# A change to a kernel

A Trainium2 kernel in Tile for eight cores. Each change is traced through the code before it is run; then its result is given, and at the end why.

## The inputs

From the reference program:

~~~python
kernel_name = 'mk_flamingo_gated_d2_seqx_r8_d9e3c0'
~~~

The reference program's inputs, by name, type and shape, before any split over the cores:

~~~text
x: bfloat16 [4, 256, 128]
ctx_1024: bfloat16 [4, 256, 128]
g_xattn: bfloat16 [2]
g_ffn: bfloat16 [2]
L0_xattn_W_q: bfloat16 [128, 128]
L0_xattn_W_k: bfloat16 [128, 128]
L0_xattn_W_v: bfloat16 [128, 128]
L0_xattn_b_v: bfloat16 [128]
L0_xattn_W_o: bfloat16 [128, 128]
L0_xattn_b_o: bfloat16 [128]
L0_ffn_A: bfloat16 [6, 100, 16]
L0_ffn_B: bfloat16 [6, 16, 128]
L0_ffn_w_gate: bfloat16 [128, 6]
L0_ffn_wt_w: bfloat16 [128, 128]
L0_ffn_wt_b: bfloat16 [128]
L0_ffn_wd_w: bfloat16 [128, 128]
L0_ffn_wd_b: bfloat16 [128]
L0_ffn_scale: bfloat16 [1]
L1_xattn_Wq: bfloat16 [128, 512]
L1_xattn_Wk: bfloat16 [128, 512]
L1_xattn_Wv: bfloat16 [128, 512]
L1_xattn_Wo: bfloat16 [512, 128]
L1_xattn_bo: bfloat16 [128]
L1_ffn_W1: bfloat16 [8, 128, 512]
L1_ffn_b1: bfloat16 [8, 512]
L1_ffn_W2: bfloat16 [8, 512, 128]
L1_ffn_b2: bfloat16 [8, 128]
L1_ffn_Wr: bfloat16 [128, 8]
L1_ffn_br: bfloat16 [8]
L1_ffn_gamma: bfloat16 [128]
L1_ffn_beta: bfloat16 [128]
~~~

## The kernel

This version passes the check below.

~~~python
import numpy as np
import ml_dtypes
import concourse.tile as tile
import concourse.bass as bass
from concourse import mybir
from concourse.libnrt import (
    PhysicalAddress,
    get_dma_mask_from_physical,
    logical_to_physical_core_id,
)
F32 = mybir.dt.float32
BF16 = mybir.dt.bfloat16
U32 = mybir.dt.uint32
I32 = mybir.dt.int32
U8 = mybir.dt.uint8
ACT = mybir.ActivationFunctionType
ALU = mybir.AluOpType
AX = mybir.AxisListType
ET = mybir.EngineType
NEG = -1.0e30
LOGEPS = float(np.log(np.finfo(np.float32).eps))
EXPZERO = -87.33654
SUM_LO, SUM_HI = 1.0e-30, 1.0e30
WARM0 = 5
NOK = 128 * (25 + 25 + 1)
def input_shard_spec():
    return {
        "x": (("core_a", "core_b"), None, None),
        "ctx_1024": (("core_a", "core_b"), None, None),
    }
def _consts():
    bf = ml_dtypes.bfloat16
    m = np.full((128, 2, 256), NEG, np.float32)
    key = np.arange(128)[:, None]
    for h in range(2):
        row = 2 * np.arange(128)[None, :] + h
        for kb in range(2):
            kk = key + 128 * kb
            keep = (kk < row) | ((row == 0) & (kk == 0))
            m[:, h, kb * 128:(kb + 1) * 128][keep] = 0.0
    f = np.zeros((128, 24), np.float32)
    for p in range(128):
        f[p, (p % 32) // 8] = 1.0
    f[:, 4] = 1.0
    f[1:, 14] = 1.0
    f[:, 5] = 1e-5
    f[:, 6] = -30.0
    f[:, 8:14] = np.arange(6)[None, :]
    for p in range(96):
        f[p, 16 + p // 16] = 1.0
    return m.astype(bf), f
def kernel(tc, ins, outs):
    nc = tc.nc
    out = outs[0]
    msk_np, f_np = _consts()
    msk_d = nc.inline_tensor(msk_np, name="msk_tab")
    f32c_d = nc.inline_tensor(f_np, name="f32c_tab")
    sp, act, pool = nc.sync, nc.scalar, nc.gpsimd
    ve, pe = nc.vector, nc.tensor
    with (
        tc.tile_pool(name="w", bufs=1) as W,
        tc.tile_pool(name="wk", bufs=2) as K,
        tc.tile_pool(name="psS", bufs=4, space=bass.MemoryType.PSUM) as PS,
        tc.tile_pool(name="psC", bufs=2, space=bass.MemoryType.PSUM) as PC,
        tc.tile_pool(name="psP", bufs=2, space=bass.MemoryType.PSUM) as PP,
        tc.manual_schedule(engines={ET.PE, ET.Activation, ET.DVE, ET.Pool}),
    ):
        def wt(shape, dt, name):
            return W.tile(shape, dt, name=name)
        def load(name, shape, ap, eng, dt=BF16):
            t = wt(shape, dt, "t_" + name)
            eng.dma_start(out=t[:], in_=ap)
            return t
        eps = wt([128, 1], F32, "eps")
        ve.memset(eps[:], 1e-5)
        eps_t = eps[:]
        warm = wt([128, 512], BF16, "warm")
        ve.memset(warm[:], 0.0)
        cst = wt([128, 256], BF16, "cst")
        ones = cst[:, 128:256]
        ident = cst[:, 0:128]
        pool.memset(ones, 1.0)
        pool.affine_select(ident, ones, pattern=[[1, 128]], compare_op=ALU.is_equal, fill=0.0, base=0, channel_multiplier=-1)
        negid = wt([128, 128], BF16, "negid")
        ve.tensor_scalar(negid[:], ident, NEG, None, ALU.mult)
        cen = wt([128, 128], BF16, "cen")
        ve.tensor_scalar(cen[:], ident, -1.0 / 128.0, None, ALU.add)
        xall = load("xall", [128, 2, 128], ins["x"][0].rearrange("(p s) d -> p s d", s=2), sp)
        act.preload_act_table_set("natural_log_exp_and_others")
        ctx = load("ctx", [128, 2, 128], ins["ctx_1024"][0].rearrange("(t p) d -> p t d", p=128), act)
        wk0 = load("wk0", [128, 128], ins["L0_xattn_W_k"][:, :], sp)
        mall = load("mall", [128, 2, 256], msk_d[:, :, :], sp)
        wq0 = load("wq0", [128, 128], ins["L0_xattn_W_q"][:, :], sp)
        fc = load("fc", [128, 24], f32c_d[:, :], sp, F32)
        warm_ps = PC.tile([128, 512], F32, name="warm_ps", tag="c")
        def warmup(n, cols=512):
            for _ in range(n):
                pe.matmul(warm_ps[:, 0:cols], warm[:, 0:128], warm[:, 0:cols], start=True, stop=True)
        def fill(t, n, cols=512):
            for _ in range(n):
                pe.matmul(t[:, 0:cols], warm[:, 0:128], warm[:, 0:cols], start=True, stop=True)
        pid_ve = nc.vector.partition_id()
        h_ve = nc.vector.snap(pid_ve % 2)
        pair_ve = nc.vector.snap(pid_ve // 2)
        warmup(WARM0)
        pid_pe = nc.tensor.partition_id()
        h_pe = nc.tensor.snap(pid_pe % 2)
        warmup(1, 128)
        wv0 = load("wv0", [128, 128], ins["L0_xattn_W_v"][:, :], sp)
        gx = load("gx", [128, 2], ins["g_xattn"][:].unsqueeze(0).to_broadcast([128, 2]), pool)
        gf = load("gf", [128, 2], ins["g_ffn"][:].unsqueeze(0).to_broadcast([128, 2]), pool)
        fA = load("fA", [100, 6, 16], ins["L0_ffn_A"].rearrange("e l r -> l e r"), sp)
        fB = load("fB", [96, 128], ins["L0_ffn_B"].rearrange("e r c -> (e r) c"), sp)
        wdw = load("wdw", [128, 128], ins["L0_ffn_wd_w"][:, :], sp)
        wtw = load("wtw", [128, 128], ins["L0_ffn_wt_w"][:, :], sp)
        wo0 = load("wo0", [128, 128], ins["L0_xattn_W_o"][:, :], sp)
        wg = load("wg", [128, 6], ins["L0_ffn_w_gate"][:, :], sp)
        wk1 = load("wk1", [128, 512], ins["L1_xattn_Wk"][:, :], sp)
        wq1 = load("wq1", [128, 512], ins["L1_xattn_Wq"][:, :], sp)
        wv1 = load("wv1", [128, 512], ins["L1_xattn_Wv"][:, :], sp)
        wo1 = wt([128, 2, 2, 128], BF16, "t_wo1")
        wo1_d = ins["L1_xattn_Wo"].rearrange("(a t b p) d -> t p a b d", a=2, t=2, b=2)
        for t in range(2):
            for a in range(2):
                sp.dma_start(out=wo1[64 * t:64 * t + 64, a], in_=wo1_d[t, :, a])
        w1 = load("w1", [128, 8, 512], ins["L1_ffn_W1"].rearrange("e d f -> d e f"), sp)
        w2 = load("w2", [128, 32, 128], ins["L1_ffn_W2"].rearrange("e (k p) d -> p (e k) d", p=128), sp)
        b1 = load("b1", [4, 8, 128], ins["L1_ffn_b1"].rearrange("e (k f) -> k e f", k=4), sp)
        bdm = fc[0:96, 16:22]
        fsc = load("fsc", [128, 1], ins["L0_ffn_scale"][:].unsqueeze(0).to_broadcast([128, 1]), pool)
        bv0 = load("bv0", [128, 1], ins["L0_xattn_b_v"][:].unsqueeze(1), pool)
        bo0 = load("bo0", [1, 128], ins["L0_xattn_b_o"][:].unsqueeze(0), pool)
        wtb = load("wtb", [128, 1], ins["L0_ffn_wt_b"][:].unsqueeze(1), pool)
        wdb = load("wdb", [1, 128], ins["L0_ffn_wd_b"][:].unsqueeze(0), pool)
        iot = wt([128, 6], U32, "iot")
        V9 = wt([128, 2, 16, 9], BF16, "V9")
        pool.memset(V9[:], 1.0)
        PBt = []
        for g in range(4):
            pb = wt([128, 4, 128], BF16, f"pB{g}")
            pool.memset(pb[:, :, 0:64], 0.0)
            PBt.append(pb)
        bo1 = load("bo1", [128, 128], ins["L1_xattn_bo"][:].unsqueeze(0).to_broadcast([128, 128]), pool)
        wr = load("wr", [128, 8], ins["L1_ffn_Wr"][:, :], pool)
        br = load("br", [1, 8], ins["L1_ffn_br"][:].unsqueeze(0), pool)
        b2 = load("b2", [1, 1024], ins["L1_ffn_b2"].rearrange("e f -> (e f)").unsqueeze(0), pool)
        gam = load("gam", [128, 128], ins["L1_ffn_gamma"][:].unsqueeze(0).to_broadcast([128, 128]), pool)
        bet = load("bet", [128, 128], ins["L1_ffn_beta"][:].unsqueeze(0).to_broadcast([128, 128]), pool)
        lgs = wt([128, 8], F32, "lgs")
        pool.memset(lgs[:], -3.0e38)
        VW = wt([100, 6, 129], BF16, "VW")
        pool.memset(VW[:], 1.0)
        tg = wt([128, 4], F32, "tg")
        fs2 = wt([128, 1], F32, "fs2")
        bo0s = wt([1, 128], BF16, "bo0s")
        wdbs = wt([1, 128], BF16, "wdbs")
        V3 = wt([128, 2, 8, 65], BF16, "V3")
        wo1s = wt([128, 4, 128], BF16, "wo1s")
        bo1s = wt([128, 128], F32, "bo1s")
        oh4 = wt([4, 4, 128], BF16, "oh4")
        every = wt([1, 8, 8], F32, "every")
        gat = wt([128, 4, 2, 128], BF16, "gat")
        wrf = wt([128, 8], F32, "wrf")
        gamf = wt([128, 128], F32, "gamf")
        betf = wt([128, 128], F32, "betf")
        brf = wt([1, 8], F32, "brf")
        onef = wt([1, 128], F32, "onef")
        def pool_after_tg():
            pool.tensor_copy(iot[:], fc[:, 8:14])
            ve.tensor_tensor(fs2[:], fsc[:], tg[:, 2:3], ALU.mult)
            ve.tensor_scalar(bo0s[:], bo0[:], tg[0:1, 0:1], None, ALU.mult)
            ve.tensor_scalar(wdbs[:], wdb[:], fs2[0:1, :], None, ALU.mult)
            pool.memset(V3[:, :, :, 64:65], 1.0)
            pool.memset(gat[:], 0.0)
            pool.tensor_scalar(wo1s[:], wo1[:].rearrange("p a b d -> p (a b) d"), tg[:, 1:2], None, ALU.mult)
        bo1r = wt([1, 128], BF16, "bo1r")
        def pool_mid():
            pool.tensor_scalar(bo1r[:], bo1[0:1, :], tg[0:1, 1:2], None, ALU.mult)
            pool.tensor_scalar(bo1s[:], bo1[:], tg[:, 1:2], None, ALU.mult)
            pool.memset(oh4[:], 1.0)
            pool.affine_select(oh4[:], oh4[:], pattern=[[1, 4], [0, 128]], compare_op=ALU.is_equal, fill=0.0, base=0, channel_multiplier=-1)
            pool.memset(onef[:], 1.0)
        def pool_late():
            pool.tensor_scalar(brf[:], br[:], 0.5, None, ALU.mult)
            pool.tensor_scalar(gamf[:], gam[:], tg[:, 3:4], None, ALU.mult)
            pool.tensor_scalar(betf[:], bet[:], tg[:, 3:4], None, ALU.mult)
        def cc_ps(name, shape=(128, 512), dt=F32):
            return PC.tile(list(shape), dt, name=name, tag="c")
        def pp_ps(name, shape=(128, 512), dt=F32):
            return PP.tile(list(shape), dt, name=name, tag="p")
        def s_ps(name, shape=(128, 512)):
            return PS.tile(list(shape), F32, name=name, tag="s")
        def ln_stats(src, name, hook=None):
            st = K.tile([128, 6], F32, name="st_" + name, tag="st")
            mv = W.tile([128, 2], F32, name="mv_" + name)
            rs = W.tile([128, 1], F32, name="rs_" + name)
            ve.bn_stats(st[:], src)
            ve.bn_aggr(mv[:], st[:])
            act.activation(rs[:], mv[:, 1:2], ACT.Ln, bias=eps_t, scale=1.0)
            act.activation(rs[:], rs[:], ACT.Exp, scale=-0.5)
            if hook:
                hook()
            return mv, rs
        def layernorm(src, name, hook=None):
            mv, rs = ln_stats(src, name, hook)
            xn = K.tile([128, 128], BF16, name="xn_" + name, tag="xn")
            ve.tensor_scalar(xn[:], src, mv[:, 0:1], rs[:], ALU.subtract, ALU.mult)
            return xn, mv, rs
        def to_T(src, name):
            pt = cc_ps("pT_" + name, (128, 128), BF16)
            pe.transpose(pt[:], src, ident)
            t = W.tile([128, 128], BF16, name="T_" + name)
            ve.tensor_copy(t[:], pt[:])
            return t
        def mm_rb(rsb, name):
            rb = cc_ps("rb_" + name)
            pe.matmul(rb[:, 0:128], rsb[:].to_broadcast([128, 128]), ident, start=True, stop=True)
            return rb[:, 0:128]
        sc1 = 1.0 / float(np.sqrt(8.0))
        sc2 = float(128.0 ** -0.5)
        sc3 = 0.125
        chk = wt([128, 25], F32, "chk")
        okc = wt([128, 3], BF16, "okc")
        ctxT_ps = cc_ps("ctxT_ps", (128, 2, 128), BF16)
        for t in range(2):
            pe.transpose(ctxT_ps[:, t, :], ctx[:, t, :], ident)
        xsl = xall[:, bass.ds(h_ve, 1), :].rearrange("p s d -> p (s d)")
        xn1, _, _ = layernorm(xsl, "s1")
        ctxT = wt([128, 256], BF16, "ctxT")
        act.copy(ctxT[:], ctxT_ps[:].rearrange("p t k -> p (t k)"))
        warmup(1, 384)
        xT = to_T(xn1[:], "s1")
        mh = mall[:, bass.ds(h_pe, 1), :]
        mk0 = mh[:, :, 0:64].to_broadcast([128, 4, 64])
        mk1 = mh[:, :, 192:256].to_broadcast([128, 4, 64])
        sA = [s_ps(f"sA{g}", (128, 4, 128)) for g in range(4)]
        def maskA(g):
            pe.matmul(sA[g][:, :, 0:64], ident, mk0, start=True, stop=False, skip_group_check=True)
        kT_ps = pp_ps("kT_ps")
        kT = wt([128, 256], BF16, "kT")
        q4 = wt([128, 4, 128], BF16, "q4")
        pe.matmul(kT_ps[:, 0:256], wk0[:], ctxT[:], start=True, stop=True)
        act.copy(kT[:], kT_ps[:, 0:256])
        maskA(0)
        q_ps = [cc_ps("q_ps0"), pp_ps("q_ps1")]
        for i in range(2):
            pe.matmul(q_ps[i][:, 0:128], wq0[:], xT[:], start=True, stop=True)
        for v in range(2):
            act.activation(q4[:, 2 * v, :], q_ps[0][:, 0:128], ACT.Copy, scale=fc[:, 2 * v:2 * v + 1])
            ve.tensor_scalar(q4[:, 2 * v + 1, :], q_ps[1][:, 0:128], fc[:, 2 * v + 1:2 * v + 2], None, ALU.mult)
        act.activation(tg[:, 0:2], gx[:], ACT.Exp, scale=2.0)
        act.activation(tg[:, 2:4], gf[:], ACT.Exp, scale=2.0)
        for g in range(1, 4):
            maskA(g)
        PA = [wt([128, 4, 128], BF16, f"pA{g}") for g in range(4)]
        for v in range(0, 4, 2):
            for g in range(4):
                r = slice(32 * g, 32 * g + 32)
                pe.matmul(sA[g][:, v:v + 2, :], kT[r, 0:128], q4[r, v:v + 2, :], start=False, stop=True, skip_group_check=True)
        for g in range(4):
            act.activation(PA[g][:], sA[g][:], ACT.Exp, scale=sc1)
        v_ps = pp_ps("v_ps")
        for kb in range(2):
            pe.matmul(v_ps[:, kb * 128:(kb + 1) * 128], ctxT[:, kb * 128:(kb + 1) * 128], wv0[:], start=True, stop=True)
        ve.tensor_copy(V9[:, :, :, 0:8], v_ps[:, 0:256].rearrange("p (k h d) -> p k h d", k=2, h=16))
        xo = wt([128, 128], BF16, "xo")
        ve.tensor_copy(xo[:], xsl)
        ve.tensor_scalar(tg[:], tg[:], 1.0, None, ALU.add)
        ve.reciprocal(tg[:], tg[:])
        ve.tensor_scalar(tg[:], tg[:], -2.0, 1.0, ALU.mult, ALU.add)
        pool_after_tg()
        wgc = wt([128, 6], F32, "wgc")
        aT_ps = pp_ps("aT_ps", (96, 100), BF16)
        pe.transpose(aT_ps[:], fA[:].rearrange("l e r -> l (e r)"), ident[0:100, 0:100])
        aTd = wt([96, 6, 100], BF16, "aTd")
        wdT_ps = cc_ps("wdT_ps", (128, 128), BF16)
        pe.transpose(wdT_ps[:], wdw[:], ident)
        po_ps1 = cc_ps("po")
        fill(po_ps1, 2)
        wdTs = wt([128, 128], BF16, "wdTs")
        wo0s = wt([128, 128], BF16, "wo0s")
        kT3 = wt([128, 4, 256], BF16, "kT3")
        wqT = wt([128, 4, 128], BF16, "wqT")
        G = wt([128, 8, 256], BF16, "G")
        TOK = wt([128, 6, 100], BF16, "TOK")
        ww = wt([128, 128], BF16, "ww")
        AC, VC = act.copy, ve.tensor_copy
        def mm_T(wsrc, c2, nm, alloc=pp_ps):
            k_ps = alloc(f"{nm}{c2}")
            for ci in range(2):
                c = 2 * c2 + ci
                pe.matmul(k_ps[:, ci * 256:(ci + 1) * 256], wsrc[:, c * 128:(c + 1) * 128], ctxT[:], start=True, stop=True)
            return k_ps
        def ev_T(dst, c2, k_ps, ev):
            ev(dst[:, 2 * c2:2 * c2 + 2, :], k_ps[:].rearrange("p (c k) -> p c k", c=2))
        def pc_T(dst, wsrc, c2, nm, ev):
            ev_T(dst, c2, mm_T(wsrc, c2, nm), ev)
        def mm_wqT():
            wqT_ps = pp_ps("wqT_ps", (128, 4, 128))
            for c in range(4):
                pe.matmul(wqT_ps[:, c, :], wq1[:, c * 128:(c + 1) * 128], cen[:], start=True, stop=True)
            return wqT_ps
        def ev_wqT(hf, wqT_ps):
            ve.tensor_copy(wqT[:, 2 * hf:2 * hf + 2], wqT_ps[:, 2 * hf:2 * hf + 2])
        def mm_TOK(hf):
            tk_ps = pp_ps(f"tk_ps{hf}")
            pe.matmul(tk_ps[:, 0:300], fB[:], aTd[:, hf * 3:hf * 3 + 3, :], start=True, stop=True)
            return tk_ps
        def ev_TOK(hf, tk_ps):
            act.copy(TOK[:, hf * 3:hf * 3 + 3, :], tk_ps[:, 0:300].rearrange("p (e l) -> p e l", e=3))
        def mm_VW(hf, vw_ps, es=range(3)):
            for e3 in es:
                e = hf * 3 + e3
                pe.matmul(vw_ps[:, e3, :], TOK[:, e, :], ww[:], start=(e3 == 0), stop=False, skip_group_check=True)
                pe.matmul(vw_ps[:, e3, :], wtb[:].to_broadcast([128, 100]), wdTs[:], start=False, stop=True, skip_group_check=True)
        def ev_VW(hf, vw_ps):
            act.activation(VW[:, hf * 3:hf * 3 + 3, 0:128], vw_ps[:], ACT.Copy, scale=fc[0:100, 14:15])
        def mm_G(i, alloc=pp_ps):
            g_ps = alloc(f"g_ps{i}")
            r = slice(64 * (i % 2), 64 * (i % 2) + 64)
            for ci in range(2):
                c = 2 * (i // 2) + ci
                pe.matmul(g_ps[:, ci * 256:(ci + 1) * 256], wqT[r, c, :], kT3[r, c, :], start=True, stop=True)
            return g_ps
        def ev_G(c, g_ps, ev):
            ev(G[:, 2 * c:2 * c + 2, :], g_ps[:].rearrange("p (t k) -> p t k", t=2))
        def mm_V(kb):
            v_ps = s_ps(f"v3_ps{kb}")
            pe.matmul(v_ps[:], ctxT[:, kb * 128:(kb + 1) * 128], wv1[:], start=True, stop=True)
            return v_ps
        def ev_V(kb, v_ps, ev):
            ev(V3[:, kb, :, 0:64], v_ps[:].rearrange("p (h d) -> p h d", h=8))
        po1 = po_ps1[:, 0:144].rearrange("p (h d) -> p h d", h=16)
        def pv(P, kb, gs):
            for g in gs:
                for v in range(4):
                    h = 4 * g + v
                    pe.matmul(po1[:, h, :], P[g][:, v, :], V9[:, kb, h, :], start=(kb == 0 and h == 0), stop=(kb == 1), skip_group_check=True)
        for g in range(4):
            t = s_ps(f"sB{g}", (128, 4, 64))
            r = slice(32 * g, 32 * g + 32)
            pe.matmul(t[:], ident, mk1, start=True, stop=False, skip_group_check=True)
            pe.matmul(t[:], kT[r, 128:256], q4[r, :, 64:128], start=False, stop=True, skip_group_check=True)
            act.activation(PBt[g][:, :, 64:128], t[:], ACT.Exp, scale=sc1)
            if g == 1:
                pv(PA, 0, (0, 1))
            if g == 2:
                ve.tensor_scalar(wdTs[:], wdT_ps[:], fs2[:], None, ALU.mult)
                ve.tensor_scalar(wo0s[:], wo0[:], tg[:, 0:1], None, ALU.mult)
                ve.tensor_tensor(aTd[:], aT_ps[:].unsqueeze(1).to_broadcast([96, 6, 100]), bdm.unsqueeze(2).to_broadcast([96, 6, 100]), ALU.mult)
        pv(PA, 0, (2,))
        ww_ps = s_ps("ww_ps")
        pe.matmul(ww_ps[:, 0:128], wtw[:], wdTs[:], start=True, stop=True)
        pe.matmul(ww_ps[:, 128:134], cen[:], wg[:], start=True, stop=True, skip_group_check=True)
        ve.tensor_copy(wgc[:], ww_ps[:, 128:134])
        pv(PA, 0, (3,))
        pv(PBt, 1, range(4))
        act.copy(ww[:], ww_ps[:, 0:128])
        for hf in range(2):
            ev_TOK(hf, mm_TOK(hf))
        k30 = mm_T(wk1, 0, "k3_ps", cc_ps)
        ev_T(kT3, 0, k30, AC)
        vws = [s_ps(f"vw_ps{hf}", (128, 3, 128))[0:100] for hf in range(2)]
        def s1_tail(po, z):
            fast = not z
            rec = K.tile([128, 16], F32, name="rec1" + z)[:] if z else chk[:, 0:16]
            ve.reciprocal(rec, po[:, :, 8])
            at = K.tile([128, 16, 8], BF16, name="at1" + z)
            ve.tensor_tensor(at[:], po[:, :, 0:8], rec.unsqueeze(2).to_broadcast([128, 16, 8]), ALU.mult)
            w_ps = s_ps("w_ps" + z)
            x1T_ps = s_ps("x1T_ps" + z)
            pt = cc_ps("pT_at1" + z, (128, 128), BF16)
            pe.matmul(w_ps[:, 0:128], ident, xo[:], start=True, stop=False)
            pe.matmul(w_ps[:, 0:128], ones[0:1, :], bo0s[:], start=False, stop=False)
            pe.transpose(pt[:], at[:].rearrange("p h d -> p (h d)"), ident)
            pe.matmul(x1T_ps[:, 0:128], xo[:], ident, start=True, stop=False)
            pe.matmul(x1T_ps[:, 0:128], bo0s[:], ones[0:1, :], start=False, stop=False)
            if fast:
                vws.append(mm_wqT())
            atT = W.tile([128, 128], BF16, name="T_at1" + z)
            ve.tensor_scalar(atT[:], pt[:], bv0[:], None, ALU.add)
            pe.matmul(w_ps[:, 0:128], atT[:], wo0s[:], start=False, stop=True)
            pe.matmul(x1T_ps[:, 0:128], wo0s[:], atT[:], start=False, stop=True)
            x1T = W.tile([128, 128], F32, name="x1T" + z)
            act.copy(x1T[:], x1T_ps[:, 0:128])
            if fast:
                mm_VW(0, vws[0])
            return w_ps[:, 0:128], x1T_ps, x1T
        x1s = s1_tail(po1, "")
        groups = [list(range(8))]
        with tc.collective(replica_groups=groups, shared_outs=[every[:], gat[:]], sems=2) as cc:
            acc0 = wt([128, 128], F32, "acc0")
            wr_ps = []
            def stage2(x1s, z):
                fast = not z
                x1p, x1T_ps, x1T = x1s
                rt = K.tile([128, 3], F32, name="rt" + z)
                def rt_ops(mv2, rs2):
                    pool.tensor_tensor(rt[:, 0:1], rs2[:], tg[:, 2:3], ALU.mult)
                    pool.tensor_scalar(rt[:, 1:2], mv2[:, 0:1], rt[:, 0:1], -1.0, ALU.mult, ALU.mult)
                    pool.tensor_scalar(rt[:, 2:3], rt[:, 0:1], 1.0, None, ALU.add)
                def argmax(lg_ps):
                    ve.tensor_copy(lgs[:, 0:6], lg_ps[:, 0:6])
                    mx8 = K.tile([128, 8], F32, name="mx8" + z)
                    ix8 = K.tile([128, 8], U32, name="ix8" + z)
                    ve.max(mx8[:], lgs[:])
                    ve.max_index(ix8[:], mx8[:], lgs[:])
                    return ix8
                def mask(ix8):
                    mkE = K.tile([128, 6], BF16, name="mkE" + z)
                    ve.tensor_tensor(mkE[:], iot[:], ix8[:, 0:1].to_broadcast([128, 6]), ALU.not_equal)
                    return mkE
                def mm_d(d_ps, es):
                    for e in es:
                        pe.matmul(d_ps[:, 0:129], PT2[:, e, :], VW[:, e, :], start=(e == 0), stop=(e == 5))
                def gate(z):
                    lg_ps = cc_ps("lg_ps" + z)
                    pe.matmul(lg_ps[:, 0:6], x1T[:], wgc[:], start=True, stop=True)
                    return lg_ps
                PT2 = K.tile([100, 6, 128], BF16, name="PT2" + z)
                s2h = []
                if fast:
                    st = K.tile([128, 6], F32, name="st_s2", tag="st")
                    mv2 = wt([128, 2], F32, "mv_s2")
                    nmu = wt([128, 1], BF16, "nmu")
                    rs2 = wt([128, 1], F32, "rs_s2")
                    rsb = wt([128, 1], BF16, "rsb_s2")
                    ve.bn_stats(st[:], x1p)
                    ve.bn_aggr(mv2[:], st[:])
                    act.activation(rs2[:], mv2[:, 1:2], ACT.Ln, bias=eps_t, scale=1.0)
                    act.activation(rsb[:], rs2[:], ACT.Exp, scale=-0.5)
                    ve.tensor_scalar(nmu[:], mv2[:, 0:1], -1.0, None, ALU.mult)
                    ev_wqT(0, vws[2])
                    lg_ps = gate("")
                    mm_VW(1, vws[1], (0,))
                    pe.matmul(x1T_ps[:, 0:128], nmu[:].to_broadcast([128, 128]), ident, start=False, stop=True, skip_group_check=True)
                    mm_VW(1, vws[1], (1, 2))
                    x1c = wt([128, 128], BF16, "x1c")
                    act.copy(x1c[:], x1T_ps[:, 0:128])
                    act.activation(rs2[:], rs2[:], ACT.Exp, scale=-0.5)
                    rt_ops(mv2, rs2)
                    pool_mid()
                    rb = mm_rb(rsb, "s2")
                    x2f = s_ps("s2_0")
                    ev_VW(0, vws[0])
                    ev_VW(1, vws[1])
                    g0 = mm_G(0)
                    ix8 = argmax(lg_ps)
                    x2T = W.tile([128, 128], BF16, name="T_s2")
                    ve.tensor_tensor(x2T[:], x1c[:], rb, ALU.mult)
                    mkE = mask(ix8)
                    for hf in range(2):
                        s2f = x2f if hf == 0 else s_ps(f"s2_{hf}")
                        s2 = s2f[0:100, 0:384].rearrange("p (e l) -> p e l", e=3)
                        for e3 in range(3):
                            pe.matmul(s2[:, e3, :], TOK[:, hf * 3 + e3, :], x2T[:], start=(e3 == 0), stop=False, skip_group_check=True)
                        for e3 in range(3):
                            e = hf * 3 + e3
                            pe.matmul(s2[:, e3, :], mkE[:, e:e + 1].to_broadcast([128, 100]), negid[:], start=False, stop=(e3 == 2), skip_group_check=True)
                        act.activation(PT2[:, hf * 3:hf * 3 + 3, :], s2, ACT.Exp, bias=fc[0:100, 6:7], scale=sc2)
                    ev_G(0, g0, VC)
                    ev_wqT(1, vws[2])
                    base1 = K.tile([128, 128], F32, name="base1")
                    ve.tensor_scalar(base1[:], x1p, rt[:, 2:3], rt[:, 1:2], ALU.mult, ALU.add)
                    k31 = mm_T(wk1, 1, "k3_ps")
                    dx_ps = cc_ps("dx_ps")
                    pe.matmul(dx_ps[:, 0:128], ones[0:1, :], wdbs[:], start=True, stop=False)
                    pe.matmul(dx_ps[:, 0:128], x2T[:], wdTs[:], start=False, stop=True)
                    pe.matmul(dx_ps[:, 128:136], cen[:], wr[:], start=True, stop=True, skip_group_check=True)
                    wr_ps.append(dx_ps)
                    d_ps = s_ps("d_ps")
                    mm_d(d_ps, range(6))
                    ev_T(kT3, 1, k31, AC)
                    ev_G(1, mm_G(1), AC)
                    base2 = K.tile([128, 128], F32, name="base2")
                    ve.tensor_tensor(base2[:], dx_ps[:, 0:128], base1[:], ALU.add)
                else:
                    xn2, mv2, rs2 = layernorm(x1p, "s2" + z)
                    rt_ops(mv2, rs2)
                    base1 = K.tile([128, 128], F32, name="base1" + z)
                    act.activation(base1[:], x1p, ACT.Identity, bias=rt[:, 1:2], scale=rt[:, 2:3])
                    x2T = to_T(xn2[:], "s2" + z)
                    mkE = mask(argmax(gate(z)))
                    dx_ps = cc_ps("dx_ps" + z)
                    pe.matmul(dx_ps[:, 0:128], ones[0:1, :], wdbs[:], start=True, stop=False)
                    pe.matmul(dx_ps[:, 0:128], x2T[:], wdTs[:], start=False, stop=True)
                    m2 = K.tile([128, 3], F32, name="m2" + z)
                    for hf in range(2):
                        s2 = s_ps(f"s2_{hf}" + z)[:, 0:300].rearrange("p (e l) -> p e l", e=3)
                        pe.matmul(s2, x2T[:], TOK[:, hf * 3:hf * 3 + 3, :], start=True, stop=False)
                        pe.matmul(s2, negid[:], mkE[:, hf * 3:hf * 3 + 3].unsqueeze(2).to_broadcast([128, 3, 100]), start=False, stop=True)
                        ve.tensor_reduce(m2[:, hf:hf + 1], s2, op=ALU.max, axis=AX.XY)
                        s2h.append(s2)
                    ve.tensor_tensor(m2[:, 2:3], m2[:, 0:1], m2[:, 1:2], ALU.max)
                    ve.tensor_scalar(m2[:, 2:3], m2[:, 2:3], -sc2, None, ALU.mult)
                    P2 = K.tile([128, 6, 100], BF16, name="P2" + z)
                    for hf in range(2):
                        act.activation(P2[:, hf * 3:hf * 3 + 3, :], s2h[hf], ACT.Exp, bias=m2[:, 2:3], scale=sc2)
                    for hf in range(2):
                        tp = pp_ps(f"tp2_{hf}" + z, (128, 3, 128), BF16)
                        for e3 in range(3):
                            pe.transpose(tp[0:100, e3, :], P2[:, hf * 3 + e3, :], ident)
                        ve.tensor_copy(PT2[:, hf * 3:hf * 3 + 3, :], tp[0:100, :, :])
                if not fast:
                    d_ps = s_ps("d_ps" + z)
                    mm_d(d_ps, range(6))
                rec2 = K.tile([128, 1], F32, name="rec2" + z)[:] if z else chk[:, 16:17]
                ve.reciprocal(rec2, d_ps[:, 128:129])
                x2 = W.tile([128, 128], F32, name="x2" + z)
                if fast:
                    ve.scalar_tensor_tensor(x2[:], d_ps[:, 0:128], rec2, base2[:], ALU.mult, ALU.add)
                    pool.tensor_tensor(acc0[:], x2[:], bo1s[:], ALU.add)
                    dd = K.tile([128, 128], F32, name="dd")
                    pool.tensor_tensor(dd[:], x2[:], base1[:], ALU.subtract)
                    lim = K.tile([128, 2], F32, name="lim")
                    pool.tensor_scalar(lim[:, 0:1], tg[:, 2:3], -80.0, None, ALU.mult)
                    pool.tensor_tensor(lim[:, 1:2], lim[:, 0:1], lim[:, 0:1], ALU.mult)
                    pool.tensor_tensor(dd[:], dd[:], dd[:], ALU.mult)
                    n = 64
                    while n:
                        pool.tensor_tensor(dd[:, 0:n], dd[:, 0:n], dd[:, n:2 * n], ALU.add)
                        n //= 2
                    pool.tensor_scalar(okc[:, 2:3], dd[:, 0:1], lim[:, 1:2], None, ALU.is_le)
                else:
                    dx = K.tile([128, 128], F32, name="dx" + z)
                    ve.tensor_copy(dx[:], dx_ps[:, 0:128])
                    dd = K.tile([128, 128], F32, name="dd" + z)
                    ve.scalar_tensor_tensor(dd[:], d_ps[:, 0:128], rec2, dx[:], ALU.mult, ALU.add)
                    lim = K.tile([128, 3], F32, name="lim" + z)
                    ve.tensor_scalar(lim[:, 0:1], tg[:, 2:3], 0.0, 2.0, ALU.is_ge, ALU.mult)
                    ve.tensor_scalar(lim[:, 0:1], lim[:, 0:1], -1.0, None, ALU.add)
                    ve.tensor_tensor(lim[:, 1:2], lim[:, 0:1], tg[:, 2:3], ALU.mult)
                    ve.tensor_scalar(lim[:, 1:2], lim[:, 1:2], EXPZERO, None, ALU.mult)
                    gm = K.tile([128, 128], U8, name="gm" + z)
                    ve.tensor_scalar(gm[:], dd[:], lim[:, 0:1], lim[:, 1:2], ALU.mult, ALU.is_lt)
                    le = K.tile([128, 128], F32, name="le" + z)
                    ve.memset(le[:], LOGEPS)
                    ve.tensor_scalar(le[:], le[:], tg[:, 2:3], None, ALU.mult)
                    ve.copy_predicated(dd[:], gm[:], le[:])
                    ve.tensor_tensor(x2[:], dd[:], base1[:], ALU.add)
                return x2
            x2 = stage2(x1s, "")
            x3 = wt([128, 128], F32, "x3")
            fli = wt([1, 1], I32, "fli")
            x3T4 = wt([128, 128], F32, "x3T4")
            yr = wt([128, 8], F32, "yr")
            yrs = []
            def router_rows(z):
                yr_ps = pp_ps("yr_ps" + z)
                pe.matmul(yr_ps[:, 0:8], x3T4[:], wrf[:], start=True, stop=True)
                return yr_ps
            okt = K.tile([128, 25], BF16, name="okt")
            okt2 = K.tile([128, 25], BF16, name="okt2")
            pool_late()
            def stage3(x2, z):
                fast = not z
                if z:
                    pool.tensor_tensor(acc0[:], x2[:], bo1s[:], ALU.add)
                if fast:
                    g2 = mm_G(2)
                    v30 = mm_V(0)
                    v31 = mm_V(1)
                    x2b = wt([128, 128], BF16, "x2b")
                    act.copy(x2b[:], x2[:])
                    st = K.tile([128, 6], F32, name="st_s3", tag="st")
                    mv3 = wt([128, 2], F32, "mv_s3")
                    rsb3 = wt([128, 1], BF16, "rsb_s3")
                    ve.bn_stats(st[:], x2[:])
                    ve.bn_aggr(mv3[:], st[:])
                    ve.tensor_scalar(wrf[:], wr_ps[0][:, 128:136], 1.0 / 256.0, None, ALU.mult)
                    act.activation(mv3[:, 1:2], mv3[:, 1:2], ACT.Ln, bias=eps_t, scale=1.0)
                    act.activation(rsb3[:], mv3[:, 1:2], ACT.Exp, scale=-0.5)
                    s30 = s_ps("s3_0", (128, 2, 2, 128))
                    s30f = s30[:].rearrange("p a b c -> p (a b c)")
                    x2T_ps = cc_ps("x2T_ps", (128, 128), BF16)
                    pe.transpose(x2T_ps[:], x2b[:], ident)
                    g3 = mm_G(3)
                    x2c = wt([128, 128], BF16, "x2c")
                    ve.tensor_copy(x2c[:], x2T_ps[:])
                    rb3 = mm_rb(rsb3, "s3")
                    fill(s30f, 1)
                    x3T = W.tile([128, 128], BF16, name="T_s3")
                    ve.tensor_tensor(x3T[:], x2c[:], rb3, ALU.mult)
                    ev_V(0, v30, AC)
                    ev_V(1, v31, AC)
                    ev_G(2, g2, VC)
                    ev_G(3, g3, VC)
                else:
                    xn3, _, _ = layernorm(x2[:], "s3" + z)
                    x3T = to_T(xn3[:], "s3" + z)
                P3 = []
                if fast:
                    def scores3(hp):
                        s3 = s30 if hp == 0 else s33 if hp == 3 else s_ps(f"s3_{hp}", (128, 2, 2, 128))
                        for hi in range(2):
                            for kb in range(2):
                                pe.matmul(s3[:, hi, kb, :], G[:, 2 * hp + hi, kb * 128:(kb + 1) * 128], x3T[:], start=True, stop=True)
                        p3 = K.tile([128, 2, 2, 128], BF16, name=f"p3_{hp}", tag=f"p3_{hp}")
                        act.activation(p3[:], s3[:], ACT.Exp, scale=sc3)
                        P3.append(p3)
                    scores3(0)
                    scores3(1)
                    scores3(2)
                    s33 = s_ps("s3_3", (128, 2, 2, 128))
                xa_ps = s_ps("xa_ps" + z)
                ons = []
                def mm_o3(hp):
                    if fast:
                        p3 = P3[hp]
                        rec3 = chk[:, 17 + 2 * hp:19 + 2 * hp]
                    else:
                        p3 = K.tile([128, 2, 2, 128], BF16, name=f"p3_{hp}" + z, tag="p3" + z)
                        rec3 = K.tile([128, 2], F32, name=f"rec3_{hp}" + z, tag="rec3" + z)[:]
                        s3 = s_ps(f"s3_{hp}" + z, (128, 2, 256))
                        for hi in range(2):
                            pe.matmul(s3[:, hi, :], x3T[:], G[:, 2 * hp + hi, :], start=True, stop=True)
                        m3 = K.tile([128, 2], F32, name=f"m3_{hp}" + z, tag="m3" + z)
                        ve.tensor_reduce(m3[:], s3[:], op=ALU.max, axis=AX.X)
                        ve.tensor_scalar(m3[:], m3[:], -sc3, None, ALU.mult)
                        pq = K.tile([128, 2, 256], BF16, name=f"pq3_{hp}" + z, tag="pq3" + z)
                        for hi in range(2):
                            act.activation(pq[:, hi, :], s3[:, hi, :], ACT.Exp, bias=m3[:, hi:hi + 1], scale=sc3)
                        tp = pp_ps(f"tp3_{hp}" + z, (128, 2, 2, 128), BF16)
                        for hi in range(2):
                            for kb in range(2):
                                pe.transpose(tp[:, hi, kb, :], pq[:, hi, kb * 128:(kb + 1) * 128], ident)
                        ve.tensor_copy(p3[:], tp[:])
                    o3 = (s_ps if hp % 2 else cc_ps)(f"o3_{hp}" + z)[:, 0:130].rearrange("p (h d) -> p h d", h=2)
                    for hi in range(2):
                        h = 4 * (hp // 2) + hp % 2 + 2 * hi
                        for kb in range(2):
                            pe.matmul(o3[:, hi, :], p3[:, hi, kb, :], V3[:, kb, h, :], start=(kb == 0), stop=(kb == 1))
                    on = K.tile([128, 2, 64], BF16, name=f"on_{hp}" + z, tag=f"on_{hp}")
                    ve.reciprocal(rec3, o3[:, :, 64])
                    ve.tensor_tensor(on[:], o3[:, :, 0:64], rec3.unsqueeze(2).to_broadcast([128, 2, 64]), ALU.mult)
                    ons.append(on)
                def mm_tr(hp):
                    pt = pp_ps(f"pT_o3_{hp}" + z, (128, 128), BF16)
                    pe.transpose(pt[:], ons[hp][:].rearrange("p h d -> p (h d)"), ident)
                    oT = K.tile([128, 128], BF16, name=f"oT_{hp}" + z, tag=f"oT_{hp}")
                    (AC if fast and hp in (1, 2) else VC)(oT[:], pt[:])
                    return oT
                def mm_xa(hp, oT):
                    pe.matmul(xa_ps[:, 0:128], oT[:], wo1s[:, hp, :], start=(hp == 0), stop=(hp == 3))
                def mm_xT(hps):
                    for hp in hps:
                        pe.matmul(xT_ps[:, 0:128], wo1s[:, hp, :], oTs[hp][:], start=False, stop=(hp == 3))
                oTs = []
                mm_o3(0)
                if fast:
                    scores3(3)
                mm_o3(1)
                oTs.append(mm_tr(0))
                mm_o3(2)
                oTs.append(mm_tr(1))
                if fast:
                    xT_ps = s_ps("xT_ps")
                mm_o3(3)
                if fast:
                    hold = cc_ps("hold")
                    fill(hold, 1)
                mm_xa(0, oTs[0])
                mm_xa(1, oTs[1])
                oTs.append(mm_tr(2))
                if fast:
                    ve.tensor_scalar(okt[:], chk[:], SUM_LO, None, ALU.is_ge, ALU.add, accum_out=okc[:, 0:1])
                    ve.tensor_scalar(okt2[:], chk[:], SUM_HI, None, ALU.is_le, ALU.add, accum_out=okc[:, 1:2])
                    pe.matmul(xT_ps[:, 0:128], ident, x2c[:], start=True, stop=False)
                    pe.matmul(xT_ps[:, 0:128], bo1r[:], ones[0:1, :], start=False, stop=False)
                oTs.append(mm_tr(3))
                mm_xa(2, oTs[2])
                if fast:
                    mm_xT(range(3))
                mm_xa(3, oTs[3])
                if fast:
                    mm_xT((3,))
                    act.copy(x3T4[:], xT_ps[:, 0:128])
                ve.tensor_tensor(x3[:], acc0[:], xa_ps[:, 0:128], ALU.add)
                if fast:
                    ok_ps = cc_ps("ok_ps")
                    for i in range(3):
                        pe.matmul(ok_ps[0:1, 0:1], okc[:, i:i + 1], ones[:, 0:1], start=(i == 0), stop=(i == 2))
                    act.copy(fli[:], ok_ps[0:1, 0:1])
                    fill(hold, 1)
                    yrs.append(router_rows(""))
                return x3
            stage3(x2, "")
            xn4 = wt([128, 128], BF16, "xn4")
            xn4f = wt([128, 128], F32, "xn4f")
            x4T = wt([128, 128], BF16, "x4T")
            xb = wt([128, 128], F32, "xb")
            lrow = wt([1, 8], F32, "lrow")
            mv4 = wt([128, 2], F32, "mv_s4")
            rs4 = wt([128, 1], F32, "rs_s4")
            ln4 = wt([128, 1], F32, "ln_s4")
            def stage4_stats(z):
                st = K.tile([128, 6], F32, name="st_s4" + z, tag="st")
                ve.bn_stats(st[:], x3[:])
                ve.bn_aggr(mv4[:], st[:])
                flag = None
                if not z:
                    flag = nc.values_load(fli[0:1, 0:1], min_val=0, max_val=NOK)
                    act.copy(yr[:], yrs[0][:, 0:8])
                act.activation(ln4[:], mv4[:, 1:2], ACT.Ln, bias=eps_t, scale=1.0)
                if z:
                    x3b = K.tile([128, 128], BF16, name="x3b" + z)
                    act.copy(x3b[:], x3[:])
                    pt = cc_ps("pT_x3" + z, (128, 128), BF16)
                    pe.transpose(pt[:], x3b[:], ident)
                    act.copy(x3T4[:], pt[:])
                    act.copy(yr[:], router_rows(z)[:, 0:8])
                return flag
            flag = stage4_stats("")
            with tc.If(flag < NOK):
                z = "_r"
                s1 = s_ps("s1" + z)
                for kb in range(2):
                    pe.matmul(s1[:, kb * 128:(kb + 1) * 128], mh[:, 0, kb * 128:(kb + 1) * 128], ident, start=True, stop=True)
                mq = K.tile([128, 256], F32, name="mq" + z)
                ve.tensor_copy(mq[:], s1[:, 0:256])
                po_sb = K.tile([128, 16, 9], F32, name="po_sb" + z)
                with tc.For_i(0, 4, 1) as v:
                    qv = K.tile([128, 128], BF16, name="qv" + z)
                    ve.tensor_copy(qv[:], q4[:, bass.ds(v, 1), :].rearrange("p o k -> p (o k)"))
                    vv = K.tile([128, 2, 4, 9], BF16, name="vv" + z)
                    for kb in range(2):
                        ve.tensor_copy(vv[:, kb], V9[:, kb].rearrange("p (g v) d -> p v g d", g=4)[:, bass.ds(v, 1), :, :].rearrange("p o g d -> p (o g) d"))
                    po_ps = cc_ps("po" + z)[:, 0:36].rearrange("p (g d) -> p g d", g=4)
                    for g in range(4):
                        r = slice(32 * g, 32 * g + 32)
                        s1b = s_ps(f"s1b_{g}" + z)
                        pe.matmul(s1b[:, 0:256], qv[r, :], kT[r, :], start=True, stop=True)
                        sm = K.tile([128, 256], F32, name=f"sm1_{g}" + z, tag="sm1" + z)
                        ve.tensor_tensor(sm[:], mq[:], s1b[:, 0:256], ALU.add)
                        m1 = K.tile([128, 1], F32, name=f"m1_{g}" + z, tag="m1" + z)
                        ve.tensor_reduce(m1[:], sm[:], op=ALU.max, axis=AX.X)
                        ve.tensor_scalar(m1[:], m1[:], -sc1, None, ALU.mult)
                        pq = K.tile([128, 256], BF16, name=f"pq1_{g}" + z, tag="pq1" + z)
                        act.activation(pq[:], sm[:], ACT.Exp, bias=m1[:], scale=sc1)
                        tp = pp_ps(f"tp1_{g}" + z, (128, 2, 128), BF16)
                        for kb in range(2):
                            pe.transpose(tp[:, kb, :], pq[:, kb * 128:(kb + 1) * 128], ident)
                        pt1 = K.tile([128, 2, 128], BF16, name=f"pt1_{g}" + z, tag="pt1" + z)
                        ve.tensor_copy(pt1[:], tp[:])
                        for kb in range(2):
                            pe.matmul(po_ps[:, g, :], pt1[:, kb, :], vv[:, kb, g, :], start=(kb == 0), stop=(kb == 1))
                    ve.tensor_copy(po_sb[:].rearrange("p (g v) d -> p v g d", g=4)[:, bass.ds(v, 1), :, :].rearrange("p o g d -> p (o g) d"), po_ps)
                po = po_sb[:]
                x1r = s1_tail(po, z)
                x2r = stage2(x1r, z)
                stage3(x2r, z)
                stage4_stats(z)
            act.activation(rs4[:], ln4[:], ACT.Exp, scale=-0.5)
            lr_ps = pp_ps("lr_ps")
            pe.matmul(lr_ps[0:1, 0:8], rs4[:], yr[:], start=True, stop=True)
            ve.tensor_tensor(lrow[:], lr_ps[0:1, 0:8], brf[:], ALU.add)
            act.preload_act_table_set("gelu_and_others")
            inc = cc.remote_dma_broadcast_einops(every[:], lrow[:], remote_sem=cc.sems[0], repeat="R p f -> S p R f")
            ve.tensor_scalar(xn4[:], x3[:], mv4[:, 0:1], rs4[:], ALU.subtract, ALU.mult)
            h0_ps = s_ps("h_ps0", (128, 4, 128))
            h0f = h0_ps[:].rearrange("p b r -> p (b r)")
            fill(h0f, 3)
            pt = cc_ps("pT_s4", (128, 128), BF16)
            pe.transpose(pt[:], xn4[:], ident)
            ve.tensor_copy(x4T[:], pt[:])
            ve.tensor_scalar(xn4f[:], x3[:], mv4[:, 0:1], rs4[:], ALU.subtract, ALU.mult)
            pool.tensor_tensor(xb[:], betf[:], x3[:], ALU.add)
            cc.wait_inc(cc.sems[0], inc, acquire=[every[:]])
            fill(h0f, 4)
            ev = every[:].rearrange("p (a b) f -> p a b f", b=2)[:, bass.ds(pair_ve, 1), :, :]
            lg4 = K.tile([1, 8], F32, name="lg4")
            ve.tensor_tensor(lg4[:], ev[:, 0, 0, :], ev[:, 0, 1, :], ALU.add)
            m4 = K.tile([1, 8], F32, name="m4")
            i4 = K.tile([1, 8], U32, name="i4")
            ve.max(m4[:], lg4[:])
            ve.max_index(i4[:], m4[:], lg4[:])
            w1f = w1[:].rearrange("p e f -> p (e f)")
            w2f = w2[:].rearrange("p k d -> p (k d)")
            es, hs, hT = [], [], []
            _, es = nc.values_load_multi_w_load_instructions(i4[0:1, 0:2], engines=(ET.PE,), min_val=0, max_val=7, skip_runtime_bounds_check_because="max_index over 8 logits")
            b1f = b1[:].rearrange("k e f -> k (e f)")
            for k in range(2):
                e = es[k]
                h_ps = h0_ps if k == 0 else s_ps(f"h_ps{k}", (128, 4, 128))
                pe.matmul(h_ps[:], b1f[:, bass.ds(e * 128, 128)], oh4[:], start=True, stop=False, skip_group_check=True)
                for blk in range(4):
                    pe.matmul(h_ps[:, blk, :], w1f[:, bass.ds(e * 512 + blk * 128, 128)], x4T[:], start=False, stop=(blk == 3), skip_group_check=True)
                hs.append(h_ps)
                hT.append(K.tile([128, 4, 128], BF16, name=f"hT{k}"))
            z4 = K.tile([1, 8], F32, name="z4")
            ve.tensor_scalar(z4[:], m4[:], m4[:, 0:1], None, ALU.subtract)
            th = K.tile([1, 8], F32, name="th")
            act.activation(th[:], z4[:], ACT.Tanh, scale=0.5)
            dn = K.tile([1, 8], F32, name="dn")
            ve.tensor_scalar(dn[:], th[:], -1.0, 1.0, ALU.mult, ALU.add)
            ve.reciprocal(dn[:], dn[:])
            ex = K.tile([1, 8], F32, name="ex")
            zs = K.tile([1, 1], F32, name="zs")
            ve.scalar_tensor_tensor(ex[:], th[:], 1.0, dn[:], ALU.add, ALU.mult, accum_out=zs[:])
            ve.reciprocal(zs[:], zs[:])
            pd = K.tile([1, 1], F32, name="pd")
            ve.tensor_scalar(pd[:], ex[:, 0:1], ex[:, 1:2], zs[:], ALU.subtract, ALU.mult)
            act.activation(hT[0][:], hs[0][:], ACT.Gelu)
            th2 = K.tile([1, 1], F32, name="th2")
            act.activation(th2[:], pd[:], ACT.Tanh, scale=0.5)
            for q in range(2):
                act.activation(hT[1][:, 2 * q:2 * q + 2], hs[1][:, 2 * q:2 * q + 2], ACT.Gelu)
            cw = K.tile([1, 2], F32, name="cw")
            ve.tensor_scalar(cw[:, 0:1], th2[:], 0.5, 0.5, ALU.mult, ALU.add)
            ve.tensor_scalar(cw[:, 1:2], th2[:], -0.5, 0.5, ALU.mult, ALU.add)
            y = None
            for k in range(2):
                e = es[k]
                o_ps = cc_ps(f"o_ps{k}", (128, 128))
                pe.matmul(o_ps[:], ones[0:1, :], b2[0:1, bass.ds(e * 128, 128)], start=True, stop=False)
                for blk in range(4):
                    pe.matmul(o_ps[:], hT[k][:, blk, :], w2f[:, bass.ds(e * 512 + blk * 128, 128)], start=False, stop=(blk == 3))
                if k == 0:
                    cw_ps = pp_ps("cw_ps")
                    pe.matmul(cw_ps[:, 0:2], onef[:], cw[:], start=True, stop=True)
                    cwb = K.tile([128, 2], F32, name="cwb")
                    ve.tensor_copy(cwb[:], cw_ps[:, 0:2])
                yk = K.tile([128, 128], F32, name=f"y{k}")
                ve.scalar_tensor_tensor(yk[:], o_ps[:], cwb[:, k:k + 1], xn4f[:] if k == 0 else y[:], ALU.mult, ALU.add)
                y = yk
            pl5 = act.preload_act_table_set("natural_log_exp_and_others")
            mv5, rs5 = ln_stats(y[:], "s5")
            yg = K.tile([128, 128], F32, name="yg")
            ve.scalar_tensor_tensor(yg[:], y[:], mv5[:, 0:1], gamf[:], ALU.subtract, ALU.mult)
            ot = wt([128, 128], BF16, "ot")
            ve.scalar_tensor_tensor(ot[:], yg[:], rs5[:], xb[:], ALU.mult, ALU.add)
            for arm in tc.SwitchCoreId([ET.Pool], n=512):
                rank = arm.logical % 8
                root = arm.logical - rank
                dphys = logical_to_physical_core_id(root, arm.node_id_4, trn_type="TRN2")
                pa = PhysicalAddress.from_phys(dphys)
                mask = get_dma_mask_from_physical(arm.pa.phys, dphys)
                cc.remote_dma(gat[:, rank // 2, rank % 2, :], ot[:], remote_sem=cc.sems[1], pid=pa.pnc, routing_id=pa.rid, dma_engine_mask=mask)
                if rank == 0:
                    tot = 0
                    for r in range(8):
                        sphys = logical_to_physical_core_id(root + r, arm.node_id_4, trn_type="TRN2")
                        tot += bin(get_dma_mask_from_physical(sphys, dphys)).count("1")
                    cc.wait_inc(cc.sems[1], tot, acquire=[gat[:]])
        ov = out.rearrange("b (p s) d -> p b (s d)", s=2)
        gv = gat[:].rearrange("p b s d -> p b (s d)")
        sp.dma_start(out=ov, in_=gv)
~~~

## The check

Each version is built for the chip and then run in the instruction-level simulator with its race detector on. The run must end, and the outputs must be finite and agree with the reference within bounds. A version can fail by a data race, a semaphore race, a deadlock, NaN or inf, wrong values, a read of memory that it has not written, or a refusal by the build. The simulator fills memory that was never written with NaN and refuses most reads of bytes that still belong to an earlier tile. Tile gives a tile its slot at its first write; tiles of one tag take their slots in the order in which the code first writes them, while other ready work may be reordered; a deadlock over slots is found when the kernel is built.

## Change 1, to the kernel above

~~~diff
--- before.py
+++ after.py
@@ -545,6 +545,7 @@
             x3T4 = wt([128, 128], F32, "x3T4")
             yr = wt([128, 8], F32, "yr")
             yrs = []
+            b1_pss = []
             def router_rows(z):
                 yr_ps = pp_ps("yr_ps" + z)
                 pe.matmul(yr_ps[:, 0:8], x3T4[:], wrf[:], start=True, stop=True)
@@ -683,6 +684,10 @@
                     act.copy(fli[:], ok_ps[0:1, 0:1])
                     fill(hold, 1)
                     yrs.append(router_rows(""))
+                    b1_ps = pp_ps("b1_ps", (128, 8, 4), BF16)
+                    for e in range(8):
+                        pe.transpose(b1_ps[:, e, :], b1[:, e, :], ident[0:4, 0:4])
+                    b1_pss.append(b1_ps)
                 return x3
             stage3(x2, "")
             xn4 = wt([128, 128], BF16, "xn4")
@@ -690,6 +695,8 @@
             x4T = wt([128, 128], BF16, "x4T")
             xb = wt([128, 128], F32, "xb")
             lrow = wt([1, 8], F32, "lrow")
+            b1c = wt([128, 32], F32, "b1c")
+            b1s = wt([128, 2, 4], F32, "b1s")
             mv4 = wt([128, 2], F32, "mv_s4")
             rs4 = wt([128, 1], F32, "rs_s4")
             ln4 = wt([128, 1], F32, "ln_s4")
@@ -763,6 +770,7 @@
             pt = cc_ps("pT_s4", (128, 128), BF16)
             pe.transpose(pt[:], xn4[:], ident)
             ve.tensor_copy(x4T[:], pt[:])
+            ve.tensor_copy(b1c[:], b1_pss[0][:].rearrange("p e k -> p (e k)"))
             ve.tensor_scalar(xn4f[:], x3[:], mv4[:, 0:1], rs4[:], ALU.subtract, ALU.mult)
             pool.tensor_tensor(xb[:], betf[:], x3[:], ALU.add)
             cc.wait_inc(cc.sems[0], inc, acquire=[every[:]])
@@ -777,18 +785,20 @@
             w1f = w1[:].rearrange("p e f -> p (e f)")
             w2f = w2[:].rearrange("p k d -> p (k d)")
             es, hs, hT = [], [], []
-            _, es = nc.values_load_multi_w_load_instructions(i4[0:1, 0:2], engines=(ET.PE,), min_val=0, max_val=7, skip_runtime_bounds_check_because="max_index over 8 logits")
-            b1f = b1[:].rearrange("k e f -> k (e f)")
+            z4 = K.tile([1, 8], F32, name="z4")
+            ve.tensor_scalar(z4[:], m4[:], m4[:, 0:1], None, ALU.subtract)
+            _, es = nc.values_load_multi_w_load_instructions(i4[0:1, 0:2], engines=(ET.PE, ET.DVE), min_val=0, max_val=7, skip_runtime_bounds_check_because="max_index over 8 logits")
             for k in range(2):
                 e = es[k]
                 h_ps = h0_ps if k == 0 else s_ps(f"h_ps{k}", (128, 4, 128))
-                pe.matmul(h_ps[:], b1f[:, bass.ds(e * 128, 128)], oh4[:], start=True, stop=False, skip_group_check=True)
                 for blk in range(4):
-                    pe.matmul(h_ps[:, blk, :], w1f[:, bass.ds(e * 512 + blk * 128, 128)], x4T[:], start=False, stop=(blk == 3), skip_group_check=True)
+                    pe.matmul(h_ps[:, blk, :], w1f[:, bass.ds(e * 512 + blk * 128, 128)], x4T[:], start=True, stop=True)
+                ve.tensor_copy(b1s[:, k, :], b1c[:, bass.ds(e * 4, 4)])
                 hs.append(h_ps)
                 hT.append(K.tile([128, 4, 128], BF16, name=f"hT{k}"))
-            z4 = K.tile([1, 8], F32, name="z4")
-            ve.tensor_scalar(z4[:], m4[:], m4[:, 0:1], None, ALU.subtract)
+            def gelu(k, blks):
+                for blk in blks:
+                    act.activation(hT[k][:, blk, :], hs[k][:, blk, :], ACT.Gelu, bias=b1s[:, k, blk:blk + 1], scale=1.0)
             th = K.tile([1, 8], F32, name="th")
             act.activation(th[:], z4[:], ACT.Tanh, scale=0.5)
             dn = K.tile([1, 8], F32, name="dn")
@@ -800,11 +810,11 @@
             ve.reciprocal(zs[:], zs[:])
             pd = K.tile([1, 1], F32, name="pd")
             ve.tensor_scalar(pd[:], ex[:, 0:1], ex[:, 1:2], zs[:], ALU.subtract, ALU.mult)
-            act.activation(hT[0][:], hs[0][:], ACT.Gelu)
+            gelu(0, range(4))
+            gelu(1, range(2))
             th2 = K.tile([1, 1], F32, name="th2")
             act.activation(th2[:], pd[:], ACT.Tanh, scale=0.5)
-            for q in range(2):
-                act.activation(hT[1][:, 2 * q:2 * q + 2], hs[1][:, 2 * q:2 * q + 2], ACT.Gelu)
+            gelu(1, range(2, 4))
             cw = K.tile([1, 2], F32, name="cw")
             ve.tensor_scalar(cw[:, 0:1], th2[:], 0.5, 0.5, ALU.mult, ALU.add)
             ve.tensor_scalar(cw[:, 1:2], th2[:], -0.5, 0.5, ALU.mult, ALU.add)
~~~

### Trace

1. Inventory of the diff.
   - `b1_pss = []`: a Python list.
   - End of stage 3, fast branch: `b1_ps`, PSUM tag "p", [128, 8, 4] BF16, 64 bytes a partition; eight transposes of `b1[:, e, :]`.
   - `b1c` [128, 32] F32 and `b1s` [128, 2, 4] F32 in the one-buffer SBUF pool.
   - After the `x4T` copy: VectorE copies `b1_ps` to `b1c`.
   - `z4` moves ahead of the register load; the load now targets PE and DVE; `b1f` and the bias matmul go; the W1 matmuls become `start=True, stop=True`; VectorE copies four columns to `b1s[:, k, :]`.
   - Gelu becomes one ACTIVATE per block with a bias column, and `th2` sits between halves of expert 1.

2. Are the transposes legal? The input `b1[:, e, :]` is [4, 128] on partitions 0 to 3, the identity is `ident[0:4, 0:4]`, and the output is [128, 4]. The passing shape pattern for `aT_ps` is [100, 96] with a 100 by 100 identity, so the dimensions agree. Input and output are both BF16. The Trainium skill's PSUM page says a 2-byte transpose writes pairs as one 4-byte word. Here e = 0 starts at byte 0, e = 3 at 24, e = 7 at 56; each run has four elements, unit step, on a 4-byte boundary. Every element lands at its own address.

3. Who writes what is read? `b1` is loaded by `load("b1", [4, 8, 128], ...)`, and `ident` by the early `affine_select`. The eight transposes fill all 32 columns of `b1_ps`. The transposes clear written-bits, but nothing accumulates there. The block is under `if fast:`, so it executes once and the list has exactly one entry when `b1_pss[0]` is taken. The recovery call `stage3(x2r, z)` does not append.

4. Index check. The load is "e (k f) -> k e f" with k = 4, so `b1[k, e, f]` is bias element k*128 + f of expert e. After the transpose, partition f, column e*4 + k holds it. For e = 0, columns 0..3; for e = 3, 12..15; for e = 7, 28..31, the last columns of `b1c`. `bass.ds(e * 4, 4)` with e in 0..7 stays inside 32. In `h_ps[:, blk, :]` the partition is the feature f of block blk, since W1's 128 columns are the stationary side. `bias=b1s[:, k, blk:blk + 1]` therefore matches the removed product with `oh4`, whose row k was one in block k. Values agree; the bias was BF16 before and reaches F32 exactly.

5. Does the lifetime of `b1_ps` block the tag "p", which has two slots? First writes run pT_o3_2, pT_o3_3, `yr_ps`, `b1_ps`. `yr_ps` is released by `act.copy(yr[:], yrs[0][:, 0:8])` before the If. `b1_ps` stays live until the `b1c` copy after the If. Inside the If, tag "p" serves `tp1_0`..`tp1_3` per loop trip, then `tp2_0`, `tp2_1`, `tp3_0`..`tp3_3`, `pT_o3_*` and `yr_ps_r`.

6. One slot remains for those. In trip 0, `tp1_0` is written by two transposes and read by `ve.tensor_copy(pt1[:], tp[:])` before `tp1_1` is written; trips 1 to 3 repeat that. `tp2_0` is copied to `PT2` before `tp2_1`. Each `tp3` is copied to `p3` in its own `mm_o3`, each `pt` in `mm_tr` is copied at once, and `yr_ps_r` is copied to `yr`. No two need to live together. If slots come from a free pool, as the allocator is described, a single slot serves. If they were strictly alternated, `tp1_1` would need the slot of `b1_ps`, whose last read lies after the If, and the build would find a cycle. The text describes a free pool, so this suspicion stays a residue, not a finding.

7. After the If, `lr_ps` takes the free slot and is read by the `lrow` addition. The `b1c` copy then frees the other. `cw_ps` comes later with both free.

8. Accumulation in `h_ps`. Four matmuls each have `start=True` over the same bank. Per the Trainium skill's PSUM page, `first_mm` clears bits and not data, so block 1's start leaves block 0's values. Each block is one single matmul with K = 128, so no partial sum is lost. The earlier `fill(h0f, ...)` products are overwritten in all four blocks. `skip_group_check` is not needed, as each group opens and closes in one instruction.

9. Register load on DVE. `i4` is written by `ve.max_index`; the load on PE and DVE is a tracked read of it. `e * 512 + blk * 128` is used on PE, `e * 4` on VectorE, both among the listed engines. VectorE already uses a register offset in `ev`. The same-engine read of `i4` gets its semaphore from Tile.

10. Ordering between engines. VectorE issues z4, register load, `b1s` for k = 0 and 1, then `dn` after ACT's `th`. ACT's `th` needs only z4. Gelu(0, ·) needs `hs[0]` and `b1s[:, 0]`; gelu(1, 0..1) needs `hs[1]` and `b1s[:, 1]`. `th2` needs `pd`, which needs `th`. `cw` waits on `th2`, and nothing before `th2` on ACT waits on `cw`. No cycle forms. PE's second-layer matmuls read `hT[k][:, blk, :]`, all four of which are written.

11. ACT operands: PSUM input [128, 128] F32, a [128, 1] F32 bias in SBUF, BF16 SBUF output; legal. VectorE reads `b1_ps` as BF16 PSUM, allowed at element alignment, with one PSUM input. PE's h matmuls and ACT's reads share a bank but are ordered by Tile, which serializes any same-bank pair of these two engines within one tile. SBUF growth is 160 bytes a partition before padding.

12. `oh4` is still written by `pool_mid` and no longer read; harmless. The removed bias matmul carried the wait on `oh4` and `b1`; the waits on `w1` and `x4T` remain with the block matmuls.

13. Forecast: layout, flags, indices and registers all close. The riskiest access is the long-lived `b1_ps` across the If; it closes by the immediate copy of each "p" tile there and the free slot left by `act.copy(yr[:], yrs[0][:, 0:8])`. A slot deadlock is the residual risk; a pass is expected.

Verdict before the run: it passes the check (chance of passing: 75 in 100).

### Result

The version deadlocked.

~~~text
concourse.bass_interp.DeadlockException: Deadlock detected!
Tile tp1_0_r_750 (needed by I-716, BassTileConditionalBlock from kernel.py::721) is waiting for a slot of tag 'p' of pool 'psP' (bufs=2); only 1 of that tag's slots is held (by b1_ps_678), but this control-flow block can't start until as many are free as its body uses.
If the tiles on a line above must be live at the same time, raise bufs= for their tag or give some of them another tag.
Core 0, ins I-1054, InstActivation from kernel.py::760 deadlocked waiting for instruction I-1045, InstActivation from kernel.py::711 to complete in instruction I-1054
Core 0, ins I-1054, InstActivation from kernel.py::760 deadlocked waiting for instruction I-716, BassTileConditionalBlock from kernel.py::721 to start in instruction I-1054
Core 0, ins I-1056, InstMatmult from kernel.py::762 deadlocked waiting for instruction I-1054, InstActivation from kernel.py::760 to complete in instruction I-1056
Core 0, ins I-1056, InstMatmult from kernel.py::762 deadlocked waiting for instruction I-1053, InstTensorCopy from kernel.py::718 to complete in instruction I-1056
Core 0, ins I-1056, InstMatmult from kernel.py::762 deadlocked waiting for instruction I-1052, InstMatmult from kernel.py::551 to start in instruction I-1056
Core 0, ins I-1056, InstMatmult from kernel.py::762 deadlocked waiting for instruction I-716, BassTileConditionalBlock from kernel.py::721 to start in instruction I-1056
Core 0, ins I-1057, InstTensorTensor from kernel.py::763 deadlocked waiting for instruction I-1056, InstMatmult from kernel.py::762 to complete in instruction I-1057
Core 0, ins I-1057, InstTensorTensor from kernel.py::763 deadlocked waiting for instruction I-1052, InstMatmult from kernel.py::551 to start in instruction I-1057
Core 0, ins I-1057, InstTensorTensor from kernel.py::763 deadlocked waiting for instruction I-716, BassTileConditionalBlock from kernel.py::721 to start in instruction I-1057
[cut]
~~~

## Trying a fix

The message says the conditional block cannot start until as many slots of tag 'p' are free as its body uses. `psP` has bufs=2, `b1_ps` holds one, and `tp1_0_r` is waiting. In the code, `b1_ps` is written at the end of stage 3 but last read by `ve.tensor_copy(b1c[:], ...)`, after `x4T`, beyond `tc.If(flag < NOK)`. That copy cannot run before the block, and the block cannot start before the copy releases the slot. Step 6 counted tiles live together inside the body, but the block claims its slots at entry. The placement of the `b1c` copy set this off. A repair must end the PSUM life of `b1_ps` before the If. Copying it to SBUF there needs no further bank; `yr_ps` is already evacuated there.

~~~diff
--- before.py
+++ after.py
@@ -719,4 +719,5 @@
                 return flag
             flag = stage4_stats("")
+            ve.tensor_copy(b1c[:], b1_pss[0][:].rearrange("p e k -> p (e k)"))
             with tc.If(flag < NOK):
                 z = "_r"
@@ -771,5 +772,4 @@
             pe.transpose(pt[:], xn4[:], ident)
             ve.tensor_copy(x4T[:], pt[:])
-            ve.tensor_copy(b1c[:], b1_pss[0][:].rearrange("p e k -> p (e k)"))
             ve.tensor_scalar(xn4f[:], x3[:], mv4[:, 0:1], rs4[:], ALU.subtract, ALU.mult)
             pool.tensor_tensor(xb[:], betf[:], x3[:], ALU.add)
~~~

With the copy before the If, `yr_ps` and `b1_ps` are both released on that side, so both slots of tag "p" are free at its entry. `b1c` has one buffer of its own in SBUF, is allocated before the copy and is not written in the recovery body. No PSUM or SBUF total grows. The remaining risk is a fault hidden behind the build, in the DVE register load or the per-block Gelu; a pass is likely. Chance of passing: 88 in 100.

The patched version passed the check.

The run confirms that the build, simulator and race detector accept the patched version; it was not run on a chip. It does not time the move. The patch cures the fault and keeps all of the change. It gives up only the copy's late place: VectorE now does it before the block, ahead of the recovery and of the router work that follows the block. The sentence above that a repair must end the PSUM life of `b1_ps` before the If is too strict: making both the transposes and the copy after the block would also leave the tag free at its entry. That version was not run.

## Why change 1 failed

The rule that decides the case is in the message: a control-flow block "can't start until as many are free as its body uses". With `bufs=2` and one slot held, the body's demand must be both; the message does not print that count. The language side agrees: everything inside an If is scheduled as a discrete unit and does not interleave with instructions outside it.

Before the change, the last "p" tile made ahead of the block was `yr_ps`, and `act.copy(yr[:], yrs[0][:, 0:8])` let it go before `tc.If`. No "p" tile lived across the block.

On a chip. The build stops while the instructions are being ordered, so no program exists and nothing reaches a chip.

The trace in hindsight. Steps 5 and 6 visited the right place. Step 5 found `b1_ps` live across the If. Step 6 then went from "No two need to live together" to "a single slot serves", treating the block's tiles as taken one at a time, as in straight-line code. The suspicion it kept was strict alternation of slots, not the block's demand at entry. The treatment of `yr_ps` was a hint: its value is used only after the block, yet it is copied before it. Step 7's order after the block and step 13's claim that the long-lived access closes fall with step 6.

Step 10's "No cycle forms" covers only the late Tanh and Gelu part. Step 5 names the tag's tiles correctly, but inside the block the `tp3` and `pT_o3` tiles are interleaved: `pT_o3_0` comes before `tp3_2`. Nothing turns on that. The lines checked in steps 2, 4 and 8 are unchanged in the patched version, which passes.

To carry over. When a pool tile is written before a Tile control-flow block, is not used in its body and is still held for a use that comes after it, compare the tag's `bufs` with the slots of that tag that the body uses plus those held across the block: the block needs its slots free before it starts.
